# A change to a kernel

A Trainium2 kernel in raw Bass. Each change is traced through the code before it is run; then its result is given, and at the end why.

## The inputs

From the reference program:

~~~python
kernel_name = 'mk_adj_preln_d1_adj_r2_899ddf'
_drawn_inputs = setup_inputs
def setup_inputs(seed: int=0):
    np.random.seed(seed)
    _w = jnp.asarray
    def _rec_inputs():
        import jax
        import jax.numpy as jnp
        _gk = jax.random.key(seed)
        x = 7.22e-05 + 1 * jax.random.normal(jax.random.fold_in(_gk, 1), (4096, 512), jnp.float32)
        _a = jax.random.bernoulli(jax.random.fold_in(_gk, 2), 0.000976562, (4096, 4096))
        _af = _a.astype(jnp.float32)
        adj = _af
        return (x, adj)
    x, adj = _rec_inputs()
    def _L0_gnn_setup():
        import jax, jax.numpy as jnp
        import numpy as np
        N = 4096
        D = 512
        key = jax.random.key(seed)
        ks = jax.random.split(key, 13)
        w_scale = 1.0 / np.sqrt(D)
        inp = {'query': jax.random.normal(ks[0], (N, D), dtype=jnp.float32), 'key': jax.random.normal(ks[1], (N, D), dtype=jnp.float32), 'value': jax.random.normal(ks[2], (N, D), dtype=jnp.float32), 'adj_matrix': jax.random.randint(ks[3], (N, N), 0, 2).astype(jnp.float32), 'Wq': jax.random.normal(ks[4], (D, D), dtype=jnp.float32) * w_scale, 'bq': jax.random.normal(ks[5], (D,), dtype=jnp.float32) * 0.01, 'Wk': jax.random.normal(ks[6], (D, D), dtype=jnp.float32) * w_scale, 'bk': jax.random.normal(ks[7], (D,), dtype=jnp.float32) * 0.01, 'Wv': jax.random.normal(ks[8], (D, D), dtype=jnp.float32) * w_scale, 'bv': jax.random.normal(ks[9], (D,), dtype=jnp.float32) * 0.01, 'Wm': jax.random.normal(ks[10], (D, D), dtype=jnp.float32) * w_scale, 'bm': jax.random.normal(ks[11], (D,), dtype=jnp.float32) * 0.01}
        return inp
    _L0_gnn_all = _L0_gnn_setup()
    _L0_gnn_in = {k: v for k, v in _L0_gnn_all.items() if k in ('key', 'value', 'Wq', 'bq', 'Wk', 'bk', 'Wv', 'bv', 'Wm', 'bm')}
    del _L0_gnn_all
    return {'x': x, 'adj': adj, 'L0_gnn_key': _L0_gnn_in['key'], 'L0_gnn_value': _L0_gnn_in['value'], 'L0_gnn_Wq': _L0_gnn_in['Wq'], 'L0_gnn_bq': _L0_gnn_in['bq'], 'L0_gnn_Wk': _L0_gnn_in['Wk'], 'L0_gnn_bk': _L0_gnn_in['bk'], 'L0_gnn_Wv': _L0_gnn_in['Wv'], 'L0_gnn_bv': _L0_gnn_in['bv'], 'L0_gnn_Wm': _L0_gnn_in['Wm'], 'L0_gnn_bm': _L0_gnn_in['bm']}
def setup_inputs(seed=0):
    import zlib
    import numpy as np
    out = dict(_drawn_inputs(seed))
    spreads = {}
    factors = {'L0_gnn_bq': 45.838, 'L0_gnn_bk': 64.0, 'L0_gnn_bv': 6.794, 'L0_gnn_bm': 6.348}
    for name, (base, spread) in spreads.items():
        noise = np.random.default_rng([zlib.crc32(name.encode()), seed]).standard_normal(out[name].shape)
        drawn = base * np.exp(spread * noise) if base else spread * noise
        out[name] = jnp.asarray(drawn.astype(out[name].dtype))
    for name, factor in factors.items():
        out[name] = (out[name] * factor).astype(out[name].dtype)
    return out
~~~

## The kernel

This version passes the check below. Parts that the changes do not touch are left out, as marked.

~~~python
from contextlib import ExitStack
import concourse.bass as bass
from concourse import mybir
F32 = mybir.dt.float32
BF16 = mybir.dt.bfloat16
U32 = mybir.dt.uint32
I32 = mybir.dt.int32
ALU = mybir.AluOpType
ACT = mybir.ActivationFunctionType
AX = mybir.AxisListType
P = 128
MASKED = -1e9
THRESHOLD = 1e-5
EPS = 1e-5
TOP = 8
SLOTS = TOP
REST = 2 * TOP
FAR = 1000
GROUPS = 4
def graph_attention(nc, x, adj, keyT, valueT, kv, wq, wk, wv, wmT, bq, bk, bv, bm, records, out):
    N, D = x.shape
    T = N // P
    C = D // P
    W = 512
    J = N // W
    G = W // P
    INV = 1.0 / float(N) ** 0.5
    GW = N // GROUPS
    PARTS = 2
    SCAN = 2 * GROUPS + 8
    DOTS = SLOTS + 9
    HALF = SLOTS // 2
    assert N % (2 * P) == 0 and D == W and T > 6
    with ExitStack() as ctx:
        def sb(name, shape, dt=F32):
            return ctx.enter_context(nc.sbuf_tensor(name, shape, dt))
        def sem(name):
            return ctx.enter_context(nc.semaphore(name))
        w_scores = sb("w_scores", [P, C, D])
        w_out = sb("w_out", [P, C, D])
        w_shift = sb("w_shift", [P, C])
        b_scores = sb("b_scores", [P, D])
        b_out = sb("b_out", [P, D])
        b_shift = sb("b_shift", [P, 1])
        ident = sb("ident", [P, P])
        ones = sb("ones", [P, P])
        bias_cols = sb("bias_cols", [P, 3, C])
        half = sb("half", [P, 1])
        keys_T = sb("keys_T", [P, C, N])
        values = sb("values", [P, T, D])
        scores = sb("scores", [P, N])
        adj_t = sb("adj_t", [P, N])
        edges_kv = keys_T[:, :, :].rearrange("p c n -> p (c n)").rearrange("p (s n) -> p s n", n=2 * D)
        edges = [edges_kv[:, b * SLOTS:(b + 1) * SLOTS, :] for b in range(2)]
        values_flat = values[:, :, :].rearrange("p t n -> p (t n)")
        mask = [values_flat[:, b * N:(b + 1) * N] for b in range(2)]
        rest_edges = [edges[0], values_flat[:, 0:2 * N].rearrange("p (s n) -> p s n", n=2 * D)]
        raw_flat = values_flat[:, 2 * N:4 * N]
        raw = {n: raw_flat[:, i * C * D:(i + 1) * C * D].rearrange("p (k n) -> p k n", k=C)
               for i, n in enumerate(("wq", "wk", "wv", "wmT"))}
        staged = [raw_flat[:, b * N // PARTS:(b + 1) * N // PARTS] for b in range(2)]
        flags = T * GROUPS * TOP
        flags_bf16 = scores[:, 0:flags].bitcast(BF16).rearrange("p (k t n) -> p k t n", k=2, t=T)
        odd_all = flags_bf16[:, 0]
        more_all = flags_bf16[:, 1]
        product = [scores[:, flags + b * D:flags + (b + 1) * D] for b in range(2)]
        value_sum = scores[:, flags + 2 * D:flags + 3 * D]
        junk = adj_t[:, 0:N // 2].bitcast(BF16)
        diag = adj_t[:, N // 2:N // 2 + REST * P].rearrange("p (s n) -> p s n", s=REST)
        x_t = [sb(f"x_t{b}", [P, D]) for b in range(2)]
        x_bias = [sb(f"x_bias{b}", [P, D]) for b in range(2)]
        out_t = [sb(f"out_t{b}", [P, D]) for b in range(2)]
        stats = sb("stats", [P, 6])
        mean_var = sb("mean_var", [P, 2])
        var_eps = sb("var_eps", [P, 1])
        rstd = sb("rstd", [P, 1])
        neg_mean = sb("neg_mean", [P, 1])
        h_t = sb("h_t", [P, D])
        hT = sb("hT", [P, C, P])
        q_t = sb("q_t", [P, D])
        shift = sb("shift", [P, 1])
        ctx_t = sb("ctx_t", [P, D])
        ctxT = sb("ctxT", [P, C, P])
        cand = sb("cand", [P, GROUPS, TOP])
        where = sb("where", [P, GROUPS, TOP], U32)
        group_top = sb("group_top", [P, GROUPS, TOP])
        expected = sb("expected", [P, GROUPS, TOP])
        is_expected = sb("is_expected", [P, GROUPS, TOP])
# ... lines 89 to 96 left out
        before = sb("before", [P, P])
# ... lines 98 to 103 left out
        masked = [sb("masked", [P, SLOTS + 1]), sb("masked_rest", [P, REST + 1])]
        row_max = sb("row_max", [P, 1])
        neg_max = sb("neg_max", [P, 1])
        e_t = [sb("e_t", [P, SLOTS + 1]), sb("e_rest", [P, REST + 1])]
        above_w0 = sb("above_w0", [P, REST])
        weight = sb("weight", [P, REST])
        w0 = sb("w0", [P, 1])
        part_sums = sb("part_sums", [P, C, PARTS])
        weight_sum = sb("weight_sum", [P, 1])
        row_sum = sb("row_sum", [P, 1])
        inv_sum = sb("inv_sum", [P, 1])
        verdict = sb("verdict", [P, 8])
        verdict_i = sb("verdict_i", [P, 1], I32)
        bank = [ctx.enter_context(nc.psum_tensor(f"bank{i}", [P, W], F32)) for i in range(8)]
        p_turn, p_proj, p_shift, p_place, p_ctx, p_out, p_turn_ctx, p_spare = bank
        p_weights = [p_place, p_out, p_turn_ctx, p_spare]
        weights_in = sem("weights_in")
        late_weights_in = sem("late_weights_in")
        zeros_made = sem("zeros_made")
        consts_made = sem("consts_made")
        wide_made = sem("wide_made")
        products = sem("products")
        products_read = sem("products_read")
        bias_done = sem("bias_done")
        staged_in = [sem(f"staged_in{b}") for b in range(2)]
        staged_used = sem("staged_used")
        parts_spread = sem("parts_spread")
        blank_in = sem("blank_in")
        x_in = [sem(f"x_in{b}") for b in range(2)]
        mask_in = [sem(f"mask_in{b}") for b in range(2)]
        stats_step = sem("stats_step")
        stats_made = sem("stats_made")
        rstd_made = sem("rstd_made")
        h_made = sem("h_made")
        h_turned = sem("h_turned")
        hT_made = sem("hT_made")
        q_summed = sem("q_summed")
        q_made = sem("q_made")
        scan_step = sem("scan_step")
        mask_scanned = sem("mask_scanned")
        mask_checked = sem("mask_checked")
        columns_made = sem("columns_made")
        used_made = sem("used_made")
        place_summed = sem("place_summed")
        place_made = sem("place_made")
        flagged_made = sem("flagged_made")
# ... lines 150 to 162 left out
        x_bias_made = sem("x_bias_made")
# ... lines 164 to 180 left out
        def if_dense(eng):
            eng.wait_ge(verdict_made, 1)
            return eng.If(eng.value_load(verdict_i[0:1, 0:1], min_val=0, max_val=1) < 1)
        def dense_sync(sp):
            with if_dense(sp):
                sp.dma_start(keys_T[:, :, :], keyT.rearrange("(k p) n -> p k n", p=P)).then_inc(d["keys_in"], 16)
                sp.dma_start(values[:, :, :], kv[:, D:2 * D].rearrange("(t p) n -> p t n", p=P)).then_inc(d["values_in"], 16)
                sp.sem_inc(d["out_stored"], 16)
                with sp.Fori(0, T) as t:
                    row = sp.snap(t * P)
                    sp.wait_ge(d["x_used"], t + 1)
                    sp.dma_start(x_t[0][:, :], x[bass.ds(row, P), :]).then_inc(d["x_in"], 16)
                    sp.wait_ge(d["adj_used"], t + 1)
                    sp.dma_start(adj_t[:, :], adj[bass.ds(row, P), :]).then_inc(d["adj_in"], 16)
                    sp.wait_ge(d["out_made"], t + 1)
                    sp.dma_start(out[bass.ds(row, P), :], out_t[0][:, :]).then_inc(d["out_stored"], 16)
                sp.wait_ge(d["out_stored"], 16 * T + 16)
        def dense_gpsimd(pool):
            with if_dense(pool), pool.Fori(0, T) as t:
                pool.wait_ge(d["stats_made"], t + 1)
                nc.gpsimd.tensor_tensor(rstd[:, :], var_eps[:, :], half[:, :], ALU.pow).then_inc(d["rstd_made"], 1)
        def dense_scalar(act):
            def read_turned(to, n):
                act.wait_ge(d["turned"], n)
                nc.scalar.copy(to[:, :, :], p_turn[:, :].rearrange("p (c n) -> p c n", c=C)).then_inc(d["turn_read"], 1)
            with if_dense(act), act.Fori(0, T) as t:
                act.wait_ge(d["stats_made"], t + 1)
                nc.scalar.activation(h_t[:, :], x_t[0][:, :], ACT.Relu, bias=neg_mean[:, :]).then_inc(d["h_made"], 1)
                read_turned(hT, 3 * t + 1)
                read_turned(ctxT, 3 * t + 2)
                for j in range(J):
                    act.wait_ge(d["scores_summed"], J * t + j + 1)
                    nc.scalar.activation(scores[:, j * W:(j + 1) * W], p_scores[j % 2][:, :], ACT.Identity,
                                         bias=shift[:, :], scale=INV).then_inc(d["scores_read"], 1)
                act.wait_ge(d["max_made"], t + 1)
                nc.scalar.activation(scores[:, :], scores[:, :], ACT.Exp, bias=neg_max[:, :],
                                     accum_out=row_sum[:, :]).then_inc(d["exp_made"], 1)
                read_turned(ctxT, 3 * t + 3)
        def dense_vector(dve):
            STATS, MASKS = 3, 4 * J + 1
            with if_dense(dve):
                dve.sem_inc(d["x_used"], 1)
                dve.sem_inc(d["adj_used"], 1)
                with dve.Fori(0, T) as t:
                    alone(dve, (d["x_in"], 16 * t + 16))
                    nc.vector.bn_stats(stats[:, :], x_t[0][:, :]).then_inc(d["stats_step"], 1)
                    alone(dve, (d["stats_step"], STATS * t + 1))
                    nc.vector.bn_aggr(mean_var[:, :], stats[:, :]).then_inc(d["stats_step"], 1)
                    dve.wait_ge(d["stats_step"], STATS * t + 2)
                    nc.vector.tensor_scalar(neg_mean[:, :], mean_var[:, 0:1], -1.0, None, ALU.mult).then_inc(d["stats_step"], 1)
                    nc.vector.tensor_scalar(var_eps[:, :], mean_var[:, 1:2], EPS, None, ALU.add).then_inc(d["stats_made"], 1)
                    dve.wait_ge(d["q_summed"], t + 1)
                    dve.wait_ge(d["rstd_made"], t + 1)
                    nc.vector.scalar_tensor_tensor(q_t[:, :], p_proj[:, :], rstd[:, :], b_scores[:, :],
                                                   ALU.mult, ALU.add).then_inc(d["q_made"], 1)
                    nc.vector.scalar_tensor_tensor(shift[:, :], p_shift[:, 0:1], rstd[:, :], b_shift[:, :],
                                                   ALU.mult, ALU.add).then_inc(d["q_made"], 1)
                    dve.wait_ge(d["adj_in"], 16 * t + 16)
                    for j in range(J):
                        own = scores[:, j * W:(j + 1) * W]
                        n = MASKS * t + 4 * j
                        dve.wait_ge(d["scores_read"], J * t + j + 1)
                        nc.vector.tensor_tensor(own, own, adj_t[:, j * W:(j + 1) * W], ALU.mult).then_inc(d["mask_step"], 1)
                        dve.wait_ge(d["mask_step"], n + 1)
                        nc.vector.tensor_scalar(below[:, :], own, THRESHOLD, MASKED, ALU.is_lt, ALU.mult).then_inc(d["mask_step"], 1)
# ... lines 246 to 248 left out
                        dve.wait_ge(d["mask_step"], n + 3)
                        nc.vector.tensor_tensor(own, own, below[:, :], ALU.add).then_inc(d["mask_step"], 1)
                    dve.wait_ge(d["mask_step"], MASKS * t + 4 * J)
                    nc.vector.tensor_scalar(mean_var[:, 0:1], shift[:, :], 1.0, None, ALU.mult).then_inc(d["adj_used"], 1)
# ... lines 253 to 262 left out
                    nc.vector.tensor_scalar(ctx_t[:, :], p_ctx[:, :], inv_sum[:, :], None, ALU.mult).then_inc(d["ctx_made"], 1)
                    nc.vector.tensor_tensor(x_bias[0][:, :], x_t[0][:, :], b_out[:, :], ALU.add).then_inc(d["x_used"], 1)
                    dve.wait_ge(d["x_used"], t + 2)
                    dve.wait_ge(d["out_summed"], t + 1)
                    dve.wait_ge(d["out_stored"], 16 * t + 16)
                    nc.vector.tensor_tensor(out_t[0][:, :], p_proj[:, :], x_bias[0][:, :], ALU.add).then_inc(d["out_made"], 1)
        def dense_tensor(pe):
            def turn(source, into, count):
                for c in range(C):
                    last = nc.tensor.transpose(into[:, c * P:(c + 1) * P], source[:, c * P:(c + 1) * P], ident[:, :])
                last.then_inc(count, 1)
            with if_dense(pe):
                pe.wait_ge(d["keys_in"], 16)
                pe.wait_ge(d["values_in"], 16)
                with pe.Fori(0, T) as t:
                    pe.wait_ge(d["h_made"], t + 1)
                    turn(h_t, p_turn, d["turned"])
                    pe.wait_ge(d["turn_read"], 3 * t + 1)
# ... lines 281 to 285 left out
                    last.then_inc(d["q_summed"], 1)
                    pe.wait_ge(d["q_made"], 2 * t + 2)
                    turn(q_t, p_turn, d["turned"])
                    pe.wait_ge(d["turn_read"], 3 * t + 2)
# ... lines 290 to 311 left out
                    pe.wait_ge(d["turn_read"], 3 * t + 3)
                    for c in range(C):
                        last = nc.tensor.matmul(p_proj[:, :], ctxT[:, c, :], w_out[:, c, :], start=(c == 0), stop=(c == C - 1))
                    last.then_inc(d["out_summed"], 1)
        block = ctx.enter_context(nc.Block())
        LAST = T - 1
        PRODUCTS = 2 * C + 4
        def alone(eng, *waits):
            waits = [(semaphore, value if isinstance(value, int) else eng.to_reg(value)) for semaphore, value in waits]
            eng.wait_ge(consts_made, 1)
            for semaphore, value in waits:
                eng.wait_ge(semaphore, value)
        @block.sync
        def _(sp):
            def load_x(t, b):
                sp.dma_start(x_t[b][:, :], x[bass.ts(t, P), :]).then_inc(x_in[b], 16)
            def load_mask(t, b):
                sp.dma_start(mask[b], adj[bass.ts(t, P), :]).then_inc(mask_in[b], 16)
            def load_part(i):
                src = valueT[i // PARTS * P:(i // PARTS + 1) * P, i % PARTS * (N // PARTS):(i % PARTS + 1) * (N // PARTS)]
                sp.dma_start(staged[i % 2], src).then_inc(staged_in[i % 2], 16)
            load_x(0, 0)
            load_mask(0, 0)
            for name, src in (("wq", wq), ("wk", wk)):
                sp.dma_start(raw[name], src.rearrange("(k p) n -> p k n", p=P)).then_inc(weights_in, 16)
            for i, src in enumerate((bq, bk, bv)):
                sp.dma_start(bias_cols[:, i, :], src).then_inc(weights_in, 16)
            load_x(1, 1)
            load_mask(1, 1)
            for name, src in (("wv", wv), ("wmT", wmT)):
                sp.dma_start(raw[name], src.rearrange("(k p) n -> p k n", p=P)).then_inc(late_weights_in, 16)
            sp.dma_start(x_bias[1][:, :], bm.partition_broadcast(P)).then_inc(late_weights_in, 16)
            sp.wait_ge(consts_made, 1)
            sp.dma_start(records, blank[:, :]).then_inc(blank_in, 16)
            for b in range(2):
                sp.sem_inc(out_stored[b], 16)
            def next_mask(t, b):
                sp.wait_ge(mask_scanned, t - 1)
                sp.wait_ge(mask_checked, t - 1)
                load_mask(t, b)
            def next_x(t, b):
                sp.wait_ge(x_bias_made, t - 1)
                sp.wait_ge(h_made, t - 1)
                load_x(t, b)
            def store(t, b):
                sp.wait_ge(out_made, t + 1)
                sp.dma_start(out[bass.ts(t, P), :], out_t[b][:, :]).then_inc(out_stored[b], 16)
            next_mask(2, 0)
            sp.wait_ge(products, C + 1)
            for i in range(C * PARTS):
                if i >= 2:
                    sp.wait_ge(staged_used, i - 1)
                load_part(i)
            next_x(2, 0)
            next_mask(3, 1)
            next_x(3, 1)
            next_mask(4, 0)
            with sp.Fori(1, T // 2 - 2) as u:
                for b in range(2):
                    store(2 * u + b - 2, b)
                    next_x(2 * u + b + 2, b)
                    next_mask(2 * u + b + 3, 1 - b)
            store(T - 6, 0)
            next_x(T - 2, 0)
            next_mask(T - 1, 1)
            store(T - 5, 1)
            next_x(T - 1, 1)
            store(T - 4, 0)
            store(T - 3, 1)
            for b in range(2):
                sp.wait_ge(recorded[b], 16 * (T // 2))
            sp.dma_start(record[0][:, :], records).then_inc(rest_listed, 16)
            store(T - 2, 0)
            store(T - 1, 1)
# ... lines 386 to 390 left out
        def _(pool):
            for tile, value in ((ident, 0.0), (ones, 1.0), (before, 1.0), (half, -0.5), (expected, 1.0),
                                (flagged, 0.0), (masked[0], MASKED), (masked[1], MASKED)):
                nc.gpsimd.memset(tile[:], value).then_inc(zeros_made, 1)
            for g in range(GROUPS):
                nc.gpsimd.memset(group_top[:, g, :], float(N - g * GW)).then_inc(zeros_made, 1)
            nc.gpsimd.iota(row_numbers[:, :], pattern=[[P, T]], base=0, channel_multiplier=1).then_inc(zeros_made, 1)
            nc.gpsimd.iota(blank[:, :], pattern=[[0, REST + 1]], base=N, channel_multiplier=0).then_inc(zeros_made, 1)
            made = 8 + GROUPS + 2
            pool.wait_ge(zeros_made, made)
            nc.gpsimd.memset(expected[:, :, TOP - 1:TOP], 2.0).then_inc(zeros_made, 1)
            nc.gpsimd.affine_select(out=ident[:, :], in_=ident[:, :], compare_op=ALU.not_equal, fill=1.0,
                                    base=0, pattern=[[-1, P]], channel_multiplier=1).then_inc(zeros_made, 1)
            nc.gpsimd.affine_select(out=before[:, :], in_=before[:, :], compare_op=ALU.is_gt, fill=0.0,
                                    base=0, pattern=[[1, P]], channel_multiplier=-1).then_inc(zeros_made, 1)
            pool.wait_ge(zeros_made, made + 3)
            nc.gpsimd.affine_select(out=before[:, :], in_=before[:, :], compare_op=ALU.not_equal, fill=-float(FAR),
                                    base=0, pattern=[[1, P]], channel_multiplier=-1).then_inc(zeros_made, 1)
            pool.wait_ge(zeros_made, made + 4)
            nc.gpsimd.memset(half[:, :], -0.5).then_inc(consts_made, 1)
            nc.gpsimd.memset(edges[0], 0.0).then_inc(zeros_made, 1)
            def make_rstd(t):
                pool.wait_ge(stats_made, t + 1)
                nc.gpsimd.tensor_tensor(rstd[:, :], var_eps[:, :], half[:, :], ALU.pow).then_inc(rstd_made, 1)
            def gather_slot(into, column, arrived):
                nc.gpsimd.indirect_dma_start(
                    out=into, out_offset=None, in_=kv, in_offset=bass.IndirectOffsetOnAxis(ap=column, axis=0),
                    bounds_check=N - 1, oob_is_err=False).then_inc(arrived, 16)
            def gather(t, b, *free):
                alone(pool, (columns_made, t + 1), *free)
                for s in range(SLOTS):
                    gather_slot(edges[b][:, s, :], record[b][:, s:s + 1], edges_in[b][s // HALF])
            def add_bias(t, b):
                if not (isinstance(t, int) and t < 2):
                    pool.wait_ge(out_made, t - 1)
                nc.gpsimd.tensor_tensor(x_bias[b][:, :], x_t[b][:, :], b_out[:, :], ALU.add).then_inc(x_bias_made, 1)
            def finish(t, b):
                pool.wait_ge(out_read, t + 1)
                pool.wait_ge(x_bias_made, t + 1)
                nc.gpsimd.tensor_tensor(out_t[b][:, :], out_t[b][:, :], x_bias[b][:, :], ALU.add).then_inc(out_made, 1)
            def note(t, b):
                alone(pool, (place_made, t + 1))
                nc.gpsimd.indirect_dma_start(
                    out=records, out_offset=bass.IndirectOffsetOnAxis(ap=place_of[b][:, :], axis=0),
                    in_=record[b][:, :], in_offset=None,
                    bounds_check=P - 1, oob_is_err=False).then_inc(recorded[b], 16)
            make_rstd(0)
            pool.wait_ge(zeros_made, made + 5)
            gather(0, 0)
            nc.gpsimd.memset(edges[1], 0.0).then_inc(zeros_made, 1)
            pool.wait_ge(blank_in, 16)
            note(0, 0)
            make_rstd(1)
            pool.wait_ge(zeros_made, made + 6)
            gather(1, 1)
            pool.wait_ge(late_weights_in, 48)
            pool.wait_ge(products_read, 2 * C + 3)
            nc.gpsimd.tensor_tensor(b_out[:, :], b_out[:, :], x_bias[1][:, :], ALU.add).then_inc(bias_done, 1)
            pool.wait_ge(bias_done, 1)
            add_bias(0, 0)
            note(1, 1)
            add_bias(1, 1)
            make_rstd(2)
            gather(2, 0, (ctx_summed, 1))
            note(2, 0)
            def step(u, b):
                t = 2 * u + b
                finish(t - 2, b)
                make_rstd(t + 1)
                add_bias(t, b)
                gather(t + 1, 1 - b, (ctx_summed, t))
                note(t + 1, 1 - b)
            with pool.Fori(1, T // 2 - 1) as u:
                step(u, 0)
                step(u, 1)
            step(T // 2 - 1, 0)
            finish(LAST - 2, 1)
            add_bias(LAST, 1)
            pool.wait_ge(rest_listed, 16)
            pool.wait_ge(h_made, LAST)
            nc.gpsimd.indirect_dma_start(
                out=x_t[0][:, :], out_offset=None, in_=x,
                in_offset=bass.IndirectOffsetOnAxis(ap=record[0][:, REST:REST + 1], axis=0),
                bounds_check=N - 1, oob_is_err=False).then_inc(rest_in, 16)
            pool.wait_ge(mask_scanned, T)
            pool.wait_ge(mask_checked, T)
            for s in range(SLOTS, REST):
                gather_slot(rest_edges[1][:, s - SLOTS, :], record[0][:, s:s + 1], rest_edges_in[1])
            pool.wait_ge(ctx_summed, LAST)
            for s in range(SLOTS):
                gather_slot(rest_edges[0][:, s, :], record[0][:, s:s + 1], rest_edges_in[0])
            finish(LAST - 1, 0)
            make_rstd(T)
            pool.wait_ge(rest_in, 16)
            add_bias(T, 0)
            finish(LAST, 1)
            finish(T, 0)
            pool.wait_ge(out_made, T + 1)
            for b in range(2):
                pool.wait_ge(out_stored[b], 16 * (T // 2) + 16)
            nc.gpsimd.indirect_dma_start(
                out=out, out_offset=bass.IndirectOffsetOnAxis(ap=record[0][:, REST:REST + 1], axis=0),
                in_=out_t[0][:, :], in_offset=None,
                bounds_check=N - 1, oob_is_err=False).then_inc(rest_stored, 16)
            pool.wait_ge(rest_stored, 16)
            dense_gpsimd(pool)
        @block.scalar
        def _(act):
            def make_h(t, b):
                act.wait_ge(stats_made, t + 1)
                nc.scalar.activation(h_t[:, :], x_t[b][:, :], ACT.Relu, bias=neg_mean[:, :]).then_inc(h_made, 1)
            def turn_h(t):
                act.wait_ge(h_turned, t + 1)
                nc.scalar.copy(hT[:, :, :], p_turn[:, :].rearrange("p (c n) -> p c n", c=C)).then_inc(hT_made, 1)
            def check_mask(u, b):
                act.wait_ge(mask_in[b], 16 * u + 16)
                nc.scalar.activation(junk, mask[b], ACT.Relu, scale=-1.0,
                                     accum_out=negatives[:, bass.ds(2 * u + b, 1)]).then_inc(mask_checked, 1)
            def read_ctx(t):
                act.wait_ge(ctx_turned, t + 1)
                nc.scalar.copy(ctxT[:, :, :], p_turn_ctx[:, :].rearrange("p (c n) -> p c n", c=C)).then_inc(ctxT_made, 1)
            def exponentials(t, masked_t, e):
                act.wait_ge(max_made, t + 1)
                nc.scalar.activation(e[:, :], masked_t[:, :], ACT.Exp, bias=neg_max[:, :]).then_inc(exp_made, 1)
            def diagonals(t, slots):
                act.wait_ge(weights_made, t + 1)
                if not (isinstance(t, int) and t == 0):
                    act.wait_ge(ctx_summed, t)
                for s in range(slots):
                    ins = nc.scalar.activation(diag[:, s, :], ident[:, :], ACT.Copy, scale=weight[:, s:s + 1])
                    if (s + 1) % (slots // 2) == 0:
                        ins.then_inc(diag_made, 1)
            act.wait_ge(consts_made, 1)
            make_h(0, 0)
            check_mask(0, 0)
            act.wait_ge(weights_in, 16 * 5)
            wide = [out_t[0], out_t[1]]
            for i, b in enumerate((0, 2)):
                for c in range(C):
                    nc.scalar.activation(wide[i][:, c * P:(c + 1) * P], ones[:, :], ACT.Copy,
                                         scale=bias_cols[:, b, c:c + 1]).then_inc(wide_made, 1)
            for c in range(C):
                act.wait_ge(products, c + 1)
                nc.scalar.copy(w_scores[:, c, :], p_weights[c][:, :]).then_inc(products_read, 1)
            act.wait_ge(products, C + 1)
            nc.scalar.copy(b_scores[:, :], p_ctx[:, :]).then_inc(products_read, 1)
            nc.scalar.activation(w_shift[:, :], p_shift[:, 0:C], ACT.Copy, scale=INV)
            nc.scalar.activation(b_shift[:, :], p_shift[:, C:C + 1], ACT.Copy, scale=INV).then_inc(products_read, 1)
            turn_h(0)
            check_mask(0, 1)
            make_h(1, 1)
            turn_h(1)
            for c in range(C):
                act.wait_ge(products, C + 2 + c)
                nc.scalar.copy(w_out[:, c, :], p_weights[c][:, :]).then_inc(products_read, 1)
            act.wait_ge(products, 2 * C + 2)
            nc.scalar.copy(b_out[:, :], p_ctx[:, :]).then_inc(products_read, 1)
            for i in range(C * PARTS):
                act.wait_ge(staged_in[i % 2], 16 * (i // 2) + 16)
                if i >= 2:
                    act.wait_ge(staged_used, i - 1)
                nc.scalar.activation(junk[:, i % 2 * (N // PARTS):(i % 2 + 1) * (N // PARTS)], staged[i % 2], ACT.Identity,
                                     accum_out=part_sums[:, i // PARTS, i % PARTS:i % PARTS + 1]).then_inc(staged_used, 1)
            act.wait_ge(staged_used, C * PARTS)
            for i in range(C * PARTS):
                last = nc.scalar.activation(diag[:, i, :], ident[:, :], ACT.Copy,
                                            scale=part_sums[:, i // PARTS, i % PARTS:i % PARTS + 1])
            last.then_inc(parts_spread, 1)
            act.wait_ge(products, 2 * C + 3)
            nc.scalar.copy(value_sum, p_ctx[:, :]).then_inc(products_read, 1)
            exponentials(0, masked[0], e_t[0])
            def read_out(t, u, b):
                act.wait_ge(out_summed, t + 1)
                act.wait_ge(out_stored[b], 16 * u + 16)
                nc.scalar.copy(out_t[b][:, :], p_out[:, :]).then_inc(out_read, 1)
            def step(u, b, first=False):
                t = 2 * u + b
                diagonals(t - 1, SLOTS)
                if not first:
                    read_out(t - 2, u - 1, b)
                check_mask(u + b, 1 - b)
                make_h(t + 1, 1 - b)
                turn_h(t + 1)
                read_ctx(t - 1)
                exponentials(t, masked[0], e_t[0])
            step(0, 1, first=True)
            with act.Fori(1, T // 2 - 1) as u:
                step(u, 0)
                step(u, 1)
# ... lines 580 to 596 left out
        def _(dve):
            def row_stats(t, b, *loaded):
                alone(dve, *loaded)
                nc.vector.bn_stats(stats[:, :], x_t[b][:, :]).then_inc(stats_step, 1)
            def mean_and_var(t):
                alone(dve, (stats_step, 3 * t + 1))
                nc.vector.bn_aggr(mean_var[:, :], stats[:, :]).then_inc(stats_step, 1)
            def mean_out(t):
                dve.wait_ge(stats_step, 3 * t + 2)
                if not (isinstance(t, int) and t == 0):
                    dve.wait_ge(h_made, t)
                    dve.wait_ge(rstd_made, t)
                nc.vector.tensor_scalar(neg_mean[:, :], mean_var[:, 0:1], -1.0, None, ALU.mult).then_inc(stats_step, 1)
            def var_out(t):
                nc.vector.tensor_scalar(var_eps[:, :], mean_var[:, 1:2], EPS, None, ALU.add).then_inc(stats_made, 1)
            def find_largest(b, g):
                nc.vector.max(cand[:, g, :], mask[b][:, g * GW:(g + 1) * GW]).then_inc(scan_step, 1)
            def find_columns(t, b):
                alone(dve, (scan_step, SCAN * t + GROUPS))
                for g in range(GROUPS):
                    ins = nc.vector.max_index(where[:, g, :], cand[:, g, :], mask[b][:, g * GW:(g + 1) * GW])
                    ins.then_inc(scan_step if g < GROUPS - 1 else mask_scanned, 1)
            def make_keys(t):
                dve.wait_ge(mask_scanned, t + 1)
                nc.vector.tensor_tensor(key_of[:, :, :], group_top[:, :, :], where[:, :, :], ALU.subtract).then_inc(scan_step, 1)
                nc.vector.tensor_tensor(is_expected[:, :, :], cand[:, :, :], expected[:, :, :], ALU.is_equal).then_inc(scan_step, 1)
            def keep_edges(t):
                n = SCAN * t + 2 * GROUPS - 1
                dve.wait_ge(scan_step, n + 1)
                nc.vector.scalar_tensor_tensor(edge_key[:, :, :], cand[:, :, :], 0.0, key_of[:, :, :],
                                               ALU.is_gt, ALU.mult).then_inc(scan_step, 1)
                dve.wait_ge(scan_step, n + 2)
                nc.vector.tensor_tensor(odd_all[:, bass.ds(t, 1), :].rearrange("p a n -> p (a n)"),
                                        is_expected[:, :, :].rearrange("p g n -> p (g n)"),
                                        cand[:, :, :].rearrange("p g n -> p (g n)"), ALU.not_equal).then_inc(scan_step, 1)
            def first_top(t):
                alone(dve, (scan_step, SCAN * t + 2 * GROUPS + 2))
                nc.vector.max(top_key[:, 0:TOP], edge_key[:, :, :]).then_inc(scan_step, 1)
            def drop_top(t):
                alone(dve, (scan_step, SCAN * t + 2 * GROUPS + 4))
                nc.vector.match_replace(later_key[:, :, :], top_key[:, 0:TOP], edge_key[:, :, :], 0.0).then_inc(scan_step, 1)
            def second_top(t):
                alone(dve, (scan_step, SCAN * t + 2 * GROUPS + 5))
                nc.vector.max(top_key[:, TOP:REST], later_key[:, :, :]).then_inc(scan_step, 1)
            def make_record(t, u, b):
                dve.wait_ge(scan_step, SCAN * t + 2 * GROUPS + 6)
                if not (isinstance(u, int) and u == 0):
                    dve.wait_ge(recorded[b], 16 * u)
                nc.vector.tensor_scalar(record[b][:, 0:REST], top_key[:, :], -1.0, float(N), ALU.mult, ALU.add).then_inc(columns_made, 1)
                nc.vector.tensor_scalar(used[b][:, :], top_key[:, :], 0.0, None, ALU.is_gt).then_inc(used_made, 1)
                nc.vector.tensor_copy(record[b][:, REST:REST + 1], row_numbers[:, bass.ds(t, 1)]).then_inc(scan_step, 1)
                nc.vector.scalar_tensor_tensor(more_all[:, bass.ds(t, 1), :].rearrange("p a n -> p (a n)"),
                                               edge_key[:, :, :].rearrange("p g n -> p (g n)"), top_key[:, REST - 1:REST],
                                               edge_key[:, :, :].rearrange("p g n -> p (g n)"),
                                               ALU.is_lt, ALU.mult).then_inc(scan_step, 1)
            def make_place(t, b):
                dve.wait_ge(place_summed, t + 1)
                nc.vector.tensor_scalar(place_of[b][:, :], p_place[:, 0:1], float(FAR), None, ALU.add).then_inc(place_made, 1)
            def count_flagged(b):
                nc.vector.tensor_tensor(flagged[:, :], flagged[:, :], used[b][:, SLOTS:SLOTS + 1], ALU.add).then_inc(flagged_made, 1)
            def read_q(t):
                dve.wait_ge(q_summed, t + 1)
                dve.wait_ge(rstd_made, t + 1)
                nc.vector.scalar_tensor_tensor(q_t[:, :], p_proj[:, :], rstd[:, :], b_scores[:, :],
                                               ALU.mult, ALU.add).then_inc(q_made, 1)
            def read_shift():
                nc.vector.scalar_tensor_tensor(shift[:, :], p_shift[:, 0:1], rstd[:, :], b_shift[:, :],
                                               ALU.mult, ALU.add).then_inc(q_made, 1)
            def dot(t, i, s, key_rows):
                if i == 0:
                    dve.wait_ge(q_made, 2 * t + 2)
                if i >= 2:
                    dve.wait_ge(dot_step, DOTS * t + i - 1)
                nc.vector.tensor_tensor_reduce(out=product[i % 2], in0=key_rows, in1=q_t[:, :],
                                               scale=INV, scalar=0.0, op0=ALU.mult, op1=ALU.add,
                                               accum_out=dots[:, s:s + 1]).then_inc(dot_step, 1)
            def add_shift(t, used_t, slots):
                dve.wait_ge(dot_step, DOTS * t + slots)
                nc.vector.scalar_tensor_tensor(scaled[:, 0:slots], dots[:, 0:slots], shift[:, :], used_t[:, 0:slots],
                                               ALU.add, ALU.mult).then_inc(dot_step, 1)
            def below_threshold(t, slots):
                dve.wait_ge(dot_step, DOTS * t + slots + 1)
                nc.vector.tensor_scalar(low[:, 0:slots], scaled[:, 0:slots], THRESHOLD, MASKED, ALU.is_lt, ALU.mult).then_inc(dot_step, 1)
            def above_minus_threshold(t, slots):
                dve.wait_ge(dot_step, DOTS * t + slots + 2)
                nc.vector.scalar_tensor_tensor(low[:, 0:slots], scaled[:, 0:slots], -THRESHOLD, low[:, 0:slots],
                                               ALU.is_gt, ALU.mult).then_inc(dot_step, 1)
            def mask_low(t, masked_t, slots):
                dve.wait_ge(dot_step, DOTS * t + slots + 3)
                nc.vector.tensor_tensor(masked_t[:, 0:slots], scaled[:, 0:slots], low[:, 0:slots], ALU.add).then_inc(dot_step, 1)
            def maximum(t, masked_t, slots):
                dve.wait_ge(dot_step, DOTS * t + slots + 4)
                nc.vector.reduce_max(row_max[:, :], masked_t[:, :], AX.X).then_inc(dot_step, 1)
            def maximum_out(t, slots):
                dve.wait_ge(dot_step, DOTS * t + slots + 5)
                nc.vector.tensor_scalar(neg_max[:, :], row_max[:, :], -1.0, None, ALU.mult).then_inc(max_made, 1)
            def subtract_w0(t, e, slots):
                dve.wait_ge(exp_made, t + 1)
                nc.vector.tensor_scalar(above_w0[:, 0:slots], e[:, 0:slots], e[:, slots:slots + 1], 0.0,
                                        ALU.subtract, ALU.add, accum_out=weight_sum[:, :]).then_inc(dot_step, 1)
            def sum_row(t, e, slots):
                dve.wait_ge(dot_step, DOTS * t + slots + 6)
                nc.vector.scalar_tensor_tensor(row_sum[:, :], e[:, slots:slots + 1], float(N), weight_sum[:, :],
                                               ALU.mult, ALU.add).then_inc(dot_step, 1)
            def invert_sum(t, slots):
                dve.wait_ge(dot_step, DOTS * t + slots + 7)
                nc.vector.reciprocal(inv_sum[:, :], row_sum[:, :]).then_inc(dot_step, 1)
            def make_weights(t, e, slots):
                dve.wait_ge(dot_step, DOTS * t + slots + 8)
                nc.vector.tensor_tensor(w0[:, :], e[:, slots:slots + 1], inv_sum[:, :], ALU.mult).then_inc(dot_step, 1)
                nc.vector.tensor_scalar(weight[:, 0:slots], above_w0[:, 0:slots], inv_sum[:, :], None, ALU.mult).then_inc(weights_made, 1)
            def read_ctx(t):
                dve.wait_ge(ctx_summed, t + 1)
                nc.vector.scalar_tensor_tensor(ctx_t[:, :], value_sum, w0[:, :], p_ctx[:, :],
                                               ALU.mult, ALU.add).then_inc(ctx_made, 1)
# ... lines 712 to 802 left out
            def weights(t, e, slots):
                subtract_w0(t, e, slots)
                sum_row(t, e, slots)
                invert_sum(t, slots)
                make_weights(t, e, slots)
            def end_scores(t, used_t, masked_t, slots):
                add_shift(t, used_t, slots)
                below_threshold(t, slots)
                above_minus_threshold(t, slots)
                mask_low(t, masked_t, slots)
                maximum(t, masked_t, slots)
                maximum_out(t, slots)
# ... lines 815 to 870 left out
            def place(t, b, first=False):
                pe.wait_ge(used_made, t + 1)
                if not first:
                    pe.wait_ge(flagged_made, t)
                nc.tensor.matmul(p_place[:, 0:1], before[:, :], used[b][:, SLOTS:SLOTS + 1], start=True, stop=False)
                nc.tensor.matmul(p_place[:, 0:1], ones[:, :], flagged[:, :], start=False, stop=True).then_inc(place_summed, 1)
            def project_out(t):
                pe.wait_ge(ctx_made, t + 1)
                for c in range(C):
                    last = nc.tensor.transpose(p_turn_ctx[:, c * P:(c + 1) * P], ctx_t[:, c * P:(c + 1) * P], ident[:, :])
                last.then_inc(ctx_turned, 1)
                pe.wait_ge(ctxT_made, t + 1)
                if not (isinstance(t, int) and t == 0):
                    pe.wait_ge(out_read, t)
                for c in range(C):
                    last = nc.tensor.matmul(p_out[:, :], ctxT[:, c, :], w_out[:, c, :], start=(c == 0), stop=(c == C - 1))
                last.then_inc(out_summed, 1)
            def weigh(t, value_rows):
                half = len(value_rows) // 2
                for s, rows in enumerate(value_rows):
                    if s % half == 0:
                        pe.wait_ge(diag_made, 2 * t + s // half + 1)
                    last = nc.tensor.matmul(p_ctx[:, :], diag[:, s, :], rows, start=(s == 0), stop=(s == len(value_rows) - 1))
                last.then_inc(ctx_summed, 1)
            value_rows = [[edges[b][:, s, D:2 * D] for s in range(SLOTS)] for b in range(2)]
            rest_rows = [rest_edges[s // SLOTS][:, s % SLOTS, D:2 * D] for s in range(REST)]
            def product_of(left, right):
                for c in range(C):
                    for k in range(C):
                        last = nc.tensor.matmul(p_weights[c][:, :], raw[left][:, k, c * P:(c + 1) * P],
                                                raw[right][:, k, :], start=(k == 0), stop=(k == C - 1))
                    last.then_inc(products, 1)
# ... lines 903 to 937 left out
            def step(t, b):
                weigh(t - 1, value_rows[1 - b])
                project_q(t + 1)
                place(t + 1, 1 - b)
                project_out(t - 1)
# ... lines 943 to 958 left out
def kernel(**inputs):
# ... lines 960 to 962 left out
    def down(b):
        return np.ascontiguousarray(b.reshape(-1, P).T)
# ... lines 965 to 973 left out
    for name, a in laid.items():
        a = np.ascontiguousarray(a)
        arrays[f"in_{name}"] = a
        args[name] = nc.dram_tensor(f"in_{name}", a.shape, mybir.dt.from_np(a.dtype), kind="ExternalInput").ap()
    args["records"] = nc.dram_tensor("records", (P, REST + 1), U32, kind="Internal").ap()
    args["out"] = nc.dram_tensor("out_0", g["x"].shape, F32, kind="ExternalOutput").ap()
# ... lines 980 to 983 left out
~~~

## The check

Each version is built for the chip and then run in the instruction-level simulator with its race detector on. The run must end, and the outputs must be finite and agree with the reference within bounds. A version can fail by a data race, a semaphore race, a deadlock, NaN or inf, wrong values, a read of memory that it has not written, or a refusal by the build. The simulator fills memory that was never written with NaN and refuses most reads of bytes that still belong to an earlier tile.

## Change 1, to the kernel above

~~~diff
--- before.py
+++ after.py
@@ -30,7 +30,7 @@
     SCAN = 2 * GROUPS + 8
     DOTS = SLOTS + 9
     HALF = SLOTS // 2
-    assert N % (2 * P) == 0 and D == W and T > 6
+    assert N % (2 * P) == 0 and D == W and T > 6 and C * PARTS == 8
     with ExitStack() as ctx:
         def sb(name, shape, dt=F32):
             return ctx.enter_context(nc.sbuf_tensor(name, shape, dt))
@@ -58,7 +58,9 @@
         raw_flat = values_flat[:, 2 * N:4 * N]
         raw = {n: raw_flat[:, i * C * D:(i + 1) * C * D].rearrange("p (k n) -> p k n", k=C)
                for i, n in enumerate(("wq", "wk", "wv", "wmT"))}
-        staged = [raw_flat[:, b * N // PARTS:(b + 1) * N // PARTS] for b in range(2)]
+        second_edges = keys_T[:, 2:4, :].rearrange("p c (k n) -> p (c k) n", k=PARTS)
+        part = [second_edges[:, i, :] for i in range(4)]
+        part += [raw_flat[:, i % 2 * N // PARTS:(i % 2 + 1) * N // PARTS] for i in range(4, C * PARTS)]
         flags = T * GROUPS * TOP
         flags_bf16 = scores[:, 0:flags].bitcast(BF16).rearrange("p (k t n) -> p k t n", k=2, t=T)
         odd_all = flags_bf16[:, 0]
@@ -67,6 +69,7 @@
         value_sum = scores[:, flags + 2 * D:flags + 3 * D]
         junk = adj_t[:, 0:N // 2].bitcast(BF16)
         diag = adj_t[:, N // 2:N // 2 + REST * P].rearrange("p (s n) -> p s n", s=REST)
+        bm_wide = adj_t[:, N // 2 + SLOTS * P:N // 2 + SLOTS * P + D]
         x_t = [sb(f"x_t{b}", [P, D]) for b in range(2)]
         x_bias = [sb(f"x_bias{b}", [P, D]) for b in range(2)]
         out_t = [sb(f"out_t{b}", [P, D]) for b in range(2)]
@@ -125,9 +128,10 @@
         products = sem("products")
         products_read = sem("products_read")
         bias_done = sem("bias_done")
-        staged_in = [sem(f"staged_in{b}") for b in range(2)]
-        staged_used = sem("staged_used")
+        part_in = [sem(f"part_in{i}") for i in range(C * PARTS)]
+        parts_summed = sem("parts_summed")
         parts_spread = sem("parts_spread")
+        x_kept = sem("x_kept")
         blank_in = sem("blank_in")
         x_in = [sem(f"x_in{b}") for b in range(2)]
         mask_in = [sem(f"mask_in{b}") for b in range(2)]
@@ -327,20 +331,21 @@
                 sp.dma_start(x_t[b][:, :], x[bass.ts(t, P), :]).then_inc(x_in[b], 16)
             def load_mask(t, b):
                 sp.dma_start(mask[b], adj[bass.ts(t, P), :]).then_inc(mask_in[b], 16)
-            def load_part(i):
-                src = valueT[i // PARTS * P:(i // PARTS + 1) * P, i % PARTS * (N // PARTS):(i % PARTS + 1) * (N // PARTS)]
-                sp.dma_start(staged[i % 2], src).then_inc(staged_in[i % 2], 16)
-            load_x(0, 0)
-            load_mask(0, 0)
             for name, src in (("wq", wq), ("wk", wk)):
                 sp.dma_start(raw[name], src.rearrange("(k p) n -> p k n", p=P)).then_inc(weights_in, 16)
             for i, src in enumerate((bq, bk, bv)):
                 sp.dma_start(bias_cols[:, i, :], src).then_inc(weights_in, 16)
-            load_x(1, 1)
-            load_mask(1, 1)
+            for t in range(2):
+                load_x(t, t)
+                load_mask(t, t)
             for name, src in (("wv", wv), ("wmT", wmT)):
                 sp.dma_start(raw[name], src.rearrange("(k p) n -> p k n", p=P)).then_inc(late_weights_in, 16)
-            sp.dma_start(x_bias[1][:, :], bm.partition_broadcast(P)).then_inc(late_weights_in, 16)
+            sp.dma_start(bm_wide, bm.partition_broadcast(P)).then_inc(late_weights_in, 16)
+            def load_part(i):
+                src = valueT[i // PARTS * P:(i // PARTS + 1) * P, i % PARTS * (N // PARTS):(i % PARTS + 1) * (N // PARTS)]
+                sp.dma_start(part[i], src).then_inc(part_in[i], 16)
+            for i in range(4):
+                load_part(i)
             sp.wait_ge(consts_made, 1)
             sp.dma_start(records, blank[:, :]).then_inc(blank_in, 16)
             for b in range(2):
@@ -357,14 +362,16 @@
                 sp.wait_ge(out_made, t + 1)
                 sp.dma_start(out[bass.ts(t, P), :], out_t[b][:, :]).then_inc(out_stored[b], 16)
             next_mask(2, 0)
+            sp.wait_ge(x_kept, 1)
+            load_x(2, 0)
             sp.wait_ge(products, C + 1)
-            for i in range(C * PARTS):
-                if i >= 2:
-                    sp.wait_ge(staged_used, i - 1)
+            for i in range(4, C * PARTS):
+                if i >= 6:
+                    sp.wait_ge(parts_summed, i - 1)
                 load_part(i)
-            next_x(2, 0)
             next_mask(3, 1)
-            next_x(3, 1)
+            sp.wait_ge(x_kept, 2)
+            load_x(3, 1)
             next_mask(4, 0)
             with sp.Fori(1, T // 2 - 2) as u:
                 for b in range(2):
@@ -434,22 +441,28 @@
                     out=records, out_offset=bass.IndirectOffsetOnAxis(ap=place_of[b][:, :], axis=0),
                     in_=record[b][:, :], in_offset=None,
                     bounds_check=P - 1, oob_is_err=False).then_inc(recorded[b], 16)
+            def keep_x(t):
+                pool.wait_ge(h_made, t + 1)
+                nc.gpsimd.tensor_copy(x_bias[t][:, :], x_t[t][:, :]).then_inc(x_kept, 1)
             make_rstd(0)
+            keep_x(0)
             pool.wait_ge(zeros_made, made + 5)
             gather(0, 0)
-            nc.gpsimd.memset(edges[1], 0.0).then_inc(zeros_made, 1)
             pool.wait_ge(blank_in, 16)
             note(0, 0)
+            pool.wait_ge(q_made, 2)
             make_rstd(1)
-            pool.wait_ge(zeros_made, made + 6)
+            keep_x(1)
+            pool.wait_ge(parts_summed, 4)
             gather(1, 1)
+            note(1, 1)
             pool.wait_ge(late_weights_in, 48)
             pool.wait_ge(products_read, 2 * C + 3)
-            nc.gpsimd.tensor_tensor(b_out[:, :], b_out[:, :], x_bias[1][:, :], ALU.add).then_inc(bias_done, 1)
+            nc.gpsimd.tensor_tensor(b_out[:, :], b_out[:, :], bm_wide, ALU.add).then_inc(bias_done, 1)
             pool.wait_ge(bias_done, 1)
-            add_bias(0, 0)
-            note(1, 1)
-            add_bias(1, 1)
+            pool.wait_ge(x_kept, 2)
+            for t in range(2):
+                nc.gpsimd.tensor_tensor(x_bias[t][:, :], x_bias[t][:, :], b_out[:, :], ALU.add).then_inc(x_bias_made, 1)
             make_rstd(2)
             gather(2, 0, (ctx_summed, 1))
             note(2, 0)
@@ -520,45 +533,52 @@
                     ins = nc.scalar.activation(diag[:, s, :], ident[:, :], ACT.Copy, scale=weight[:, s:s + 1])
                     if (s + 1) % (slots // 2) == 0:
                         ins.then_inc(diag_made, 1)
+            def sum_part(i):
+                act.wait_ge(part_in[i], 16)
+                act.wait_ge(mask_checked, 2)
+                if i >= 2:
+                    act.wait_ge(parts_summed, i - 1)
+                nc.scalar.activation(junk[:, i % 2 * (N // PARTS):(i % 2 + 1) * (N // PARTS)], part[i], ACT.Identity,
+                                     accum_out=part_sums[:, i // PARTS, i % PARTS:i % PARTS + 1]).then_inc(parts_summed, 1)
+            def read_product(into, c, before):
+                act.wait_ge(products, before + c + 1)
+                nc.scalar.copy(into[:, c, :], p_weights[c][:, :]).then_inc(products_read, 1)
             act.wait_ge(consts_made, 1)
-            make_h(0, 0)
-            check_mask(0, 0)
             act.wait_ge(weights_in, 16 * 5)
             wide = [out_t[0], out_t[1]]
             for i, b in enumerate((0, 2)):
                 for c in range(C):
                     nc.scalar.activation(wide[i][:, c * P:(c + 1) * P], ones[:, :], ACT.Copy,
                                          scale=bias_cols[:, b, c:c + 1]).then_inc(wide_made, 1)
-            for c in range(C):
-                act.wait_ge(products, c + 1)
-                nc.scalar.copy(w_scores[:, c, :], p_weights[c][:, :]).then_inc(products_read, 1)
+            make_h(0, 0)
+            read_product(w_scores, 0, 0)
+            check_mask(0, 0)
+            for c in range(1, C):
+                read_product(w_scores, c, 0)
             act.wait_ge(products, C + 1)
             nc.scalar.copy(b_scores[:, :], p_ctx[:, :]).then_inc(products_read, 1)
             nc.scalar.activation(w_shift[:, :], p_shift[:, 0:C], ACT.Copy, scale=INV)
             nc.scalar.activation(b_shift[:, :], p_shift[:, C:C + 1], ACT.Copy, scale=INV).then_inc(products_read, 1)
             turn_h(0)
+            make_h(1, 1)
             check_mask(0, 1)
-            make_h(1, 1)
             turn_h(1)
+            for i in range(4):
+                sum_part(i)
             for c in range(C):
-                act.wait_ge(products, C + 2 + c)
-                nc.scalar.copy(w_out[:, c, :], p_weights[c][:, :]).then_inc(products_read, 1)
+                read_product(w_out, c, C + 1)
+                sum_part(4 + c)
+                if c == 1:
+                    exponentials(0, masked[0], e_t[0])
             act.wait_ge(products, 2 * C + 2)
             nc.scalar.copy(b_out[:, :], p_ctx[:, :]).then_inc(products_read, 1)
-            for i in range(C * PARTS):
-                act.wait_ge(staged_in[i % 2], 16 * (i // 2) + 16)
-                if i >= 2:
-                    act.wait_ge(staged_used, i - 1)
-                nc.scalar.activation(junk[:, i % 2 * (N // PARTS):(i % 2 + 1) * (N // PARTS)], staged[i % 2], ACT.Identity,
-                                     accum_out=part_sums[:, i // PARTS, i % PARTS:i % PARTS + 1]).then_inc(staged_used, 1)
-            act.wait_ge(staged_used, C * PARTS)
+            act.wait_ge(parts_summed, C * PARTS)
             for i in range(C * PARTS):
                 last = nc.scalar.activation(diag[:, i, :], ident[:, :], ACT.Copy,
                                             scale=part_sums[:, i // PARTS, i % PARTS:i % PARTS + 1])
             last.then_inc(parts_spread, 1)
             act.wait_ge(products, 2 * C + 3)
             nc.scalar.copy(value_sum, p_ctx[:, :]).then_inc(products_read, 1)
-            exponentials(0, masked[0], e_t[0])
             def read_out(t, u, b):
                 act.wait_ge(out_summed, t + 1)
                 act.wait_ge(out_stored[b], 16 * u + 16)
~~~

### Trace

1. The hunks, in diff order.
 - Assert: adds `C * PARTS == 8` (4*2).
 - `staged` becomes `part`: four pieces in `keys_T[:, 2:4, :]`, four in `raw_flat`.
 - `bm_wide`: new view into `adj_t`.
 - Semaphores: `part_in[0..7]`, `parts_summed` and `x_kept` replace `staged_in` and `staged_used`.
 - SP start: `wq`, `wk` and the biases load before x and masks, bm goes to `bm_wide`, parts 0 to 3 load at once.
 - SP later: x tiles 2 and 3 are gated by `x_kept`; parts 4 to 7 come after `products` 5.
 - Pool: `keep_x` added, `memset(edges[1])` removed, `q_made` wait added, `note(1,1)` earlier, `x_bias` updated in place.
 - ACT: `make_h(0,0)` later, `make_h(1,1)` before `check_mask(0,1)`, part sums interleaved with `w_out` reads, `exponentials(0)` earlier.

2. Geometry of `part`. N=4096, D=512, C=4, T=32. `edges_kv` has 16 slots of 1024 elements, so `edges[1]` is flat 8192 to 16383. `keys_T[:, 2:4, :]` is the same range, cut into four rows of 2048. Part 4 is `raw_flat` 0 to 2047, part 5 is 2048 to 4095; 6 and 7 repeat them. Each matches a 2048-element half of `junk`. Shapes agree.

3. Does removing the memset leave `edges[1]` unwritten where a gather skips an out-of-bounds row? Parts 0 to 3 write all 8192 elements before `pool.wait_ge(parts_summed, 4)`. An unused slot then holds finite value data. `add_shift` multiplies by `used`, so scaled is 0. `low` becomes -1e9 through both tests, so the exponential equals the masked column's and `above_w0` is 0. The context contribution is 0 times a finite number. No NaN and no value change.

4. Can `gather(1,1)` overwrite a part still being read? Each `sum_part(i)` waits for its own `part_in[i]` at 16 and, from i=2, for `parts_summed` i-1. One engine produces the count, so 4 means sums 0 to 3 are complete. The Trainium skill's DMA page warns against two in-flight DMAs sharing one semaphore; here each part has its own.

5. Parts 4 to 7. `products` 5 gates loads 4 and 5 over raw wq and wk, the same gate as the former first load. Load 6 waits `parts_summed` 5, so sum 4 has read the bytes; load 7 waits 6. Both overwrites are covered. `sum_part` waits `mask_checked` 2 before writing `junk`, after both mask checks; ACT waits `parts_summed` 8 before the spread and the later checks.

6. `bm_wide` is `adj_t` 3072 to 3583. `junk` takes 0 to 2047; `diag` begins at 2048 with 128 per slot, so `bm_wide` covers slots 8 to 11. The spread uses slots 0 to 7, as does `diagonals(t, SLOTS)`. Only the rest pass reaches slot 8, long after `bias_done`. `late_weights_in` receives three DMAs, so 48 still means all landed.

7. `x_kept`. `keep_x(0)` waits `h_made` 1, which follows `stats_made` 1, which follows x_in and `bn_stats`. SP reloads `x_t[0]` only after `x_kept` 1, so all three readers are done. Tile 1 is alike at 2. The bias loop waits `x_kept` 2 and `bias_done` 1, then raises `x_bias_made` to 2, as the two `add_bias` calls did. `next_x(4, 0)` needs `x_bias_made` 3 and `h_made` 3, unchanged. `add_bias(2)` reads `x_t[0]` after `make_rstd(2)`, hence after its load.

8. Remaining Pool counts. `zeros_made`: made+4 after the affine chain, made+5 after `memset(edges[0])`. The made+6 wait went with its memset. `products_read` still runs 4, 5, 6, then 7 to 10 for `w_out`, 11 for `b_out`, 12 for `value_sum`; 2C+3 = 11 is met at `b_out`. `read_product(w_out, c, C + 1)` waits 6+c, equal to the former C+2+c.

9. Is the new `q_made` 2 wait a cycle? `read_q(0)` needs `q_summed` 1 and `rstd_made` 1. The ACT path to that is `make_h(0)`, the score weights and `turn_h(0)`, none needing `rstd_made` 2 or Pool after `make_rstd(0)`. Vector issue order is left out, but nothing printed makes tile 0's q need tile 1's rstd.

10. ACT order around h. `make_h(1,1)` overwrites `h_t` after `turn_h(0)` has waited `h_turned` 1, so the transposes have read it. `make_h(0,0)` now waits for `weights_in`, which SP loads first and unconditionally.

11. Does `exponentials(0)` before the spread create a cycle? It waits `max_made` 1, which needs dots of tile 0, hence `q_made` 2 and `gather(0,0)`. Pool issues that gather before any wait on parts. If the vector program placed `make_place(1)` before `maximum_out(0)`, and TensorE placed `place(1)` after the value product, the spread and `max_made` would wait on each other. Both orders are in left-out lines; the printed functions do not impose that order. The question stays open as a risk rather than a finding.

12. Does `exp_made` coming before the `value_sum` copy expose `read_ctx(0)`? It waits `ctx_summed` 1; `weigh(0)` needs `diag_made`, raised by `diagonals(0)`, which ACT issues after that copy. The Trainium skill's PSUM page gives ScalarE a strict FIFO queue. `weigh(0)` also overwrites the bank `p_ctx` that the copy reads, but only after its wait on `diag_made`, which ACT raises after that copy. `diagonals(0)` overwrites `diag` after ACT has waited `products` 11.

13. `note(1,1)` earlier: it needs `place_made` 2. Pool blocks there before `b_out`, but the printed ACT and SP path through parts, spread and `value_sum` uses nothing that Pool raises later than `parts_summed` 4. SP's `x_kept` 2 is raised before it.

14. Weighing: no printed line gives a race, an unwritten read or a wrong value. The riskiest new access is the gather over `edges[1]` in place of the zeroed slots, closed by `pool.wait_ge(parts_summed, 4)` with the full cover by parts 0 to 3. The residual risk is a deadlock at the early `exponentials(0)`, resting on unseen order. A pass is forecast.

Verdict before the run: it passes the check (chance of passing: 77 in 100).

### Result

The version passed the check.

## Why change 1 passed

A near version failed with a data race:

~~~text
RaceCondition: Single-core race (core 0)
READ(rstd) without proper synchronization with prior op WRITE(rstd) which is Pool instruction #36, but this READ is only synchronized with Pool instructions through #26.
Prior Instruction I-293 :  PL TensorTensor wait:S[stats_made]>=2 out=[dt.float32@rstd_set:[[1, 128], [1, 1]]] in=[dt.float32@var_eps_set:[[1, 128], [1, 1]], dt.float32@half_set:[[1, 128], [1, 1]]] op=AluOpType.pow  update:S[rstd_made]++1
[cut]
~~~

From that version to this one:

~~~diff
--- before.py
+++ after.py
@@ -449,7 +449,8 @@
             pool.wait_ge(zeros_made, made + 5)
             gather(0, 0)
-            make_rstd(1)
             pool.wait_ge(blank_in, 16)
             note(0, 0)
+            pool.wait_ge(q_made, 2)
+            make_rstd(1)
             keep_x(1)
             pool.wait_ge(parts_summed, 4)
@@ -535,4 +536,5 @@
             def sum_part(i):
                 act.wait_ge(part_in[i], 16)
+                act.wait_ge(mask_checked, 2)
                 if i >= 2:
                     act.wait_ge(parts_summed, i - 1)
~~~

The place that could most easily break is `rstd`, one [P, 1] buffer that Pool writes for every tile. `read_q(t)` waits `q_summed` and `rstd_made` at t + 1 and then reads `rstd`; `read_shift` reads it again. Both raise `q_made`, so `q_made` 2 means that tile 0's two reads are complete. `mean_out` protects `neg_mean` and `var_eps`, but `make_rstd(1)` itself waits only on `stats_made` 2, which Vector raises before tile 0's reads of `rstd`.

In this version `pool.wait_ge(q_made, 2)` stands just before `make_rstd(1)`, so the second pow cannot overwrite `rstd` before tile 0's reads end.

The near version issued `make_rstd(1)` right after `gather(0, 0)`, without that wait. Its message names the pair: a READ of `rstd` against the Pool WRITE I-293, which waits `stats_made` >= 2 and so is `make_rstd(1)`. The READ was synchronized with Pool only through an earlier instruction, which fits tile 0's read, needing only the first pow. The printed part of the message names no reading instruction; the printed readers of `rstd` for that tile are `read_q` and `read_shift`.

The rule comes from the message and the code: a buffer's next write must wait for its earlier readers on other engines. The near version also lacked `act.wait_ge(mask_checked, 2)`; its message does not concern that line.

On a chip. No chip run of this version is shown, and a pass in the simulator leaves that open.

The trace in hindsight. Step 9 came nearest but tested the new `q_made` wait only as a possible cycle; what it protects, tile 0's reads of `rstd`, was never named.

Step 9's "none" holds for the printed ACT lines. Step 2's ranges, step 5's gates and step 8's counts recount correctly: `products_read` reaches 11 at `b_out`.



Steps 9, 11, 12 and 13 rested partly on left-out Vector or TensorE lines. The pass settles, for the simulator, the cycle feared in step 11.

To carry over. When a change moves or adds the next write of a single shared buffer in a prologue, list that buffer's readers on other engines and find the wait, on a semaphore that those readers or a later compute instruction of their engine raise, that stands before the write.
